# A change to a kernel

A Trainium2 kernel in raw Bass. Each change is traced through the code before it is run; then its result is given, and at the end why.

## The inputs

From the reference program:

~~~python
kernel_name = 'mk_gnn_ffn_d1_gnn_r8_95a2b8'
~~~

The reference program's inputs, by name, type and shape:

~~~text
x: float32 [12500, 256]
src: int32 [200000]
dst: int32 [200000]
edge_weight: float32 [200000]
L0_gnn_eps: float32 [1]
L0_gnn_W1: float32 [256, 256]
L0_gnn_b1: float32 [256]
L0_gnn_g1: float32 [256]
L0_gnn_be1: float32 [256]
L0_gnn_W2: float32 [256, 256]
L0_gnn_b2: float32 [256]
L0_gnn_g2: float32 [256]
L0_gnn_be2: float32 [256]
L0_ffn_W1: float32 [256, 1024]
L0_ffn_b1: float32 [1024]
L0_ffn_Wg: float32 [1024, 8]
L0_ffn_bg: float32 [8]
L0_ffn_Wd: float32 [8, 1024, 256]
L0_ffn_bd: float32 [8, 256]
~~~

## The kernel

This version passes the check below. Parts that the changes do not touch are left out, as marked.

~~~python
from contextlib import ExitStack
import concourse.bass as bass
from concourse import mybir
F32 = mybir.dt.float32
F32R = mybir.dt.float32r
F16 = mybir.dt.float16
BF16 = mybir.dt.bfloat16
I32 = mybir.dt.int32
ALU = mybir.AluOpType
ACT = mybir.ActivationFunctionType
AX = mybir.AxisListType
P = 128
N = 12500
E = 200000
D = 256
DH = D // P
# ... lines 17 to 19 left out
EPS = 1e-5
CH = 4
CN = CH * P
NCH = -(-N // CN)
NPAD = NCH * CN
LAST = NCH - 1
# ... lines 26 to 41 left out
ROW = D + 4
ROW_ID = D
ROW_W = D + 1
# ... lines 45 to 59 left out
PAY_GATE = HID + D
# ... lines 61 to 76 left out
        self.eng, self.sem = eng, sem
# ... lines 78 to 81 left out
    def link(self, ins):
        self.n += 1
        ins.then_inc(self.sem, 1)
        self.eng.wait_ge(self.sem, self.n)
ROOT_GUESS = float(0x5F3759DF)
def inverse_root(dve, steps, v, root, work, variance):
    steps.link(dve.tensor_scalar(v, variance, EPS, None, ALU.add))
    steps.link(dve.tensor_scalar(root.bitcast(I32), v.bitcast(I32), 1, None, ALU.arith_shift_right))
    steps.link(dve.tensor_scalar(root.bitcast(I32), root.bitcast(I32), -1.0, ROOT_GUESS, ALU.mult, ALU.add))
    for _ in range(3):
        steps.link(dve.scalar_tensor_tensor(work, root, -0.5, root, ALU.mult, ALU.mult))
        steps.link(dve.tensor_tensor(work, work, v, ALU.mult))
        steps.link(dve.scalar_tensor_tensor(root, work, 1.5, root, ALU.add, ALU.mult))
# ... lines 95 to 97 left out
    def sb(self, name, shape, dt=F32):
        return self.ctx.enter_context(self.nc.sbuf_tensor(f"{self.phase}_{name}", shape, dt))
    def ps(self, name, shape, dt=F32):
        return self.ctx.enter_context(self.nc.psum_tensor(f"{self.phase}_{name}", shape, dt))
    def sem(self, name):
        return self.ctx.enter_context(self.nc.semaphore(f"{self.phase}_{name}"))
def later(i, by):
    return not isinstance(i, int) or i >= by
# ... lines 106 to 108 left out
        self.after = m.sb("after", [P, P], BF16)
        self.rev = m.sb("rev", [P, NE])
        self.ones16 = m.sb("ones16", [P, P], BF16)
        self.line = m.sb("line", [P, P])
        self.eps1 = m.sb("eps1", [P, 1])
        self.flag = m.sb("flag", [P, 1], I32)
        self.starts = m.sb("starts", [1, NB], I32)
        self.steps = m.sem("steps")
        self.pe_turn = m.sem("pe_turn")
        self.act_turn = m.sem("act_turn")
        self.dve_turn = m.sem("dve_turn")
        self.pool_turn = m.sem("pool_turn")
        self.sp_turn = m.sem("sp_turn")
class Edges:
    def __init__(self, m):
        self.of_bucket = m.sb("of_bucket", [P, NB, 2], BF16)
        self.of_row = m.sb("of_row", [P, P, 2], BF16)
        self.of_slot = m.sb("of_slot", [P, QJ, 2], BF16)
        self.of_run = m.sb("of_run", [P, RUNS], F16)
        self.run = m.sb("run", [P, QS])
        self.down = m.sb("down", [P, 1])
        self.ident16 = m.sb("ident16", [P, P], BF16)
        self.ones = m.sb("ones", [P, P])
        self.below = m.sb("below", [P, P])
        self.change = m.sb("change", [P, P])
        self.rank = m.sb("rank", [P, P], BF16)
        self.only = m.sb("only", [P, BATCH - 1 + P], BF16)
        self.spread = m.sb("spread", [P, BATCH, P], F16)
        self.far = m.sb("far", [P, 1])
        self.bucket = m.sb("bucket", [P, NG, GT], BF16)
        self.vals = m.sb("vals", [P, NG, T2, VALS, 2], BF16)
        self.row = m.sb("row", [P, NG, GT], BF16)
        self.slot = m.sb("slot", [P, NG * T2, VALS, 2], BF16)
        self.dest = m.sb("dest", [P, NG, QS], I32)
        self.run_node = m.sb("run_node", [P, NG, QS])
        self.first = m.sb("first", [NB, NG])
        self.bases = m.sb("bases", [1, NG], I32)
    def bucket_pairs(self, i):
        return self.bucket[:, ds(i, 1), :].rearrange("p o (a u) -> p (o a) u", u=2)
def sort_edges(nc, c, k, x, src, dst, weight, gnn_eps, plain):
    with ExitStack() as ctx:
# ... lines 150 to 158 stand in the diff
        eps_in = m.sb("eps_in", [P, 1])
        hot = m.sb("hot", [P, BATCH, T2, NB, 2], BF16)
        least = m.sb("least", [NG, 1])
        most = m.sb("most", [NG, 1])
        strange = m.sb("strange", [NG, 1])
        ramp = m.sb("ramp", [P, P], I32)
        line = m.sb("line", [P, P], I32)
        down = m.sb("down", [P, 1], I32)
        rev = m.sb("rev", [P, NE], I32)
        of_bucket = m.sb("of_bucket", [P, NB, 2], I32)
        of_row = m.sb("of_row", [P, P, 2], I32)
        of_run = m.sb("of_run", [P, RUNS], I32)
        run = m.sb("run", [P, QS], I32)
        only = m.sb("only", [P, BATCH - 1 + P], I32)
        equal = m.sb("equal", [P, P])
        tiles = m.sb("tiles", [BATCH, T2, NB, 2])
        pairs = m.sb("pairs", [BATCH, T2, NB])
        upto = m.sb("upto", [BATCH, T2 + 1, NB])
        offset = m.sb("offset", [P, T2, NB, 2], F16)
        need_i = m.sb("need_i", [BATCH, NB], I32)
        need = m.sb("need", [BATCH, NB])
        base = m.sb("base", [BATCH, NB])
        place = m.sb("place", [P, BATCH, GT])
        where = m.sb("where", [P, BATCH, GT], I32)
        part = m.sb("part", [P, BATCH, GT], I32)
        runs = m.sb("runs", [NB, NG])
        runsT = m.sb("runsT", [NG, NB])
        earlier = m.sb("earlier", [NB, NG])
        total = m.sb("total", [NB, 1])
        start = m.sb("start", [NB, 1])
        at = m.sb("at", [NB, NG])
        moved = m.sb("moved", [NB, NG])
        moves = m.sb("moves", [NB, NG, 4], BF16)
        widest = m.sb("widest", [NB, 1])
        edge = m.sb("edge", [NB, NG])
        bad = m.sb("bad", [NB, 1])
        reached = m.sb("reached", [NB, 2, RUNS], BF16)
        dest = m.sb("dest", [P, NG, QS])
        raised = m.sb("raised", [P, 1])
        banks = m.ps("banks", [P, 2, 8, PITCH])
        ranks, counts = banks[:, 0], banks[:, 1]
        turned = banks.rearrange("p s (b h) f -> p s b (h f)", h=2)
        wide = counts.rearrange("p b f -> p (b f)").rearrange("p (g c) -> p g c", c=16)
        quarters = wide[:, 0:NG, :].rearrange("p g (q v) -> p g q v", v=4)
        raw = hot[:].rearrange("p g a b u -> p (g a b u)")
        nsrc, ndst, nw, nbits, nf = (raw[0:NG, 2 * GE * n:2 * GE * (n + 1)].bitcast(dt)
                                     for n, dt in enumerate((I32, I32, F32, I32, F32)))
        flat = raw[0:NG, 10 * GE:16 * GE].rearrange("p (a e) -> p a e", a=1 + VALS)
        spread = raw[:, 16 * GE:16 * GE + 2 * BATCH * P].bitcast(I32).rearrange("p (a m) -> p a m", a=BATCH)
        x_in = [m.sem(f"x_in{s}") for s in range(2)]
        edge_in = m.sem("edge_in")
        bases_in = m.sem("bases_in")
        eps_sem = m.sem("eps_in")
        pads_set = m.sem("pads_set")
# ... lines 213 to 219 stand in the diff
        stored = [m.sem(f"stored{s}") for s in range(2)]
        flat_ready = m.sem("flat_ready")
        col_done = m.sem("col_done")
        col_kept = m.sem("col_kept")
        hot_ready = m.sem("hot_ready")
        counted = m.sem("counted")
        need_ready = m.sem("need_ready")
        need_turned = m.sem("need_turned")
        runs_ready = m.sem("runs_ready")
        first_done = m.sem("first_done")
        offset_ready = m.sem("offset_ready")
        ranked = m.sem("ranked")
        reduced = m.sem("reduced")
        asked = m.sem("asked")
        answered = m.sem("answered")
        reached_ready = m.sem("reached_ready")
        placed = m.sem("placed")
        steps_sem = c.steps
        pe_turn = c.pe_turn
        act_turn = c.act_turn
        dve_turn = c.dve_turn
        COLS = 1 + VALS
        MOST = 96
        HALVES = ((0, 4), (4, T2))
        def chunk(t, i):
            return t[ds(i * CN, CN), :].rearrange("(j p) f -> p j f", p=P)
        with nc.Block() as block:
            @block.sync
            def _(sp):
                full = (NG - 1) * GE
                for to, a in ((nsrc, src), (ndst, dst), (nw, weight)):
                    sp.dma_start(to[0:MOST, :], a[0:MOST * GE].rearrange("(g e) -> g e", e=GE)).then_inc(edge_in, 16)
                sp.wait_ge(pads_set, 2)
                for to, a in ((nsrc, src), (ndst, dst), (nw, weight)):
                    sp.dma_start(to[MOST:NG - 1, :], a[MOST * GE:full].rearrange("(g e) -> g e", e=GE)).then_inc(edge_in, 16)
                    sp.dma_start(to[NG - 1:NG, 0:GLAST], a[full:E].rearrange("(o e) -> o e", o=1)).then_inc(edge_in, 16)
                sp.dma_start(ndst[NG - 1:NG, GLAST:GE],
                             dst[E - (GE - GLAST):E].rearrange("(o e) -> o e", o=1)).then_inc(edge_in, 16)
                def load(i, s):
                    sp.dma_start(xt[:, s, :, :], chunk(x, i)).then_inc(x_in[s], 16)
                def store(i, s):
                    sp.wait_ge(xn_ready, i + 1)
                    sp.dma_start(chunk(plain, i), xn[:, s]).then_inc(stored[s], 16)
# ... lines 263 to 270 left out
                with sp.Fori(1, LAST // 2, 1) as i:
                    for s in range(2):
                        sp.wait_ge(xn_ready, 2 * i + s - 1)
                        load(2 * i + s, s)
                        store(2 * i + s - 2, s)
                sp.wait_ge(slot_set, 1)
                full = (N - LAST * CN) // P
                part = (N - LAST * CN) % P
                sp.dma_start(xt[:, 0, 0:full, :],
                             x[LAST * CN:LAST * CN + full * P, :].rearrange("(j p) f -> p j f", p=P)).then_inc(x_in[0], 16)
                sp.dma_start(xt[0:part, 0, full, :], x[N - part:N, :]).then_inc(x_in[0], 16)
                for i in range(LAST - 2, NCH):
                    store(i, i % 2)
                sp.wait_ge(bases_in, 32)
                for s in range(2):
                    sp.wait_ge(stored[s], 16 * (LAST // 2 + 1 - s))
            @block.gpsimd
            def _(pool):
                pool.iota(ramp[:], [[1, P]], base=0, channel_multiplier=-1).then_inc(iotas, 1)
                pool.iota(line[:], [[1, P]], base=0, channel_multiplier=0).then_inc(iotas, 1)
                pool.iota(down[:], [[0, 1]], base=0, channel_multiplier=1).then_inc(iotas, 1)
                pool.iota(rev[:], [[-1, NE]], base=NE, channel_multiplier=0).then_inc(iotas, 1)
                pool.iota(of_bucket[:], [[1, NB], [0, 2]], base=0, channel_multiplier=0).then_inc(iotas, 1)
                pool.iota(of_row[:], [[1, P], [0, 2]], base=0, channel_multiplier=0).then_inc(iotas, 1)
                pool.iota(of_run[:], [[1, RUNS]], base=0, channel_multiplier=0).then_inc(iotas, 1)
                pool.iota(run[:], [[P, QS]], base=0, channel_multiplier=1).then_inc(iotas, 1)
                pool.iota(only[:], [[1, BATCH - 1 + P]], base=1 - BATCH, channel_multiplier=0).then_inc(iotas, 1)
                pool.wait_ge(iotas, 9)
                pool.memset(nsrc[MOST:NG, :], NO_SOURCE).then_inc(pads_set, 1)
                pool.memset(nw[MOST:NG, :], 0.0).then_inc(pads_set, 1)
                pool.wait_ge(pads_set, 2)
                pool.iota(spread, [[1, BATCH], [0, P]], base=0, channel_multiplier=-1).then_inc(iotas, 1)
            @block.scalar
            def _(act):
                def keep_column(a):
                    act.wait_ge(col_done, a + 1)
                    for b in range(4):
                        tiles = min(4, GT - 4 * b)
                        from_ps = turned[:, a % 2, b, 0:tiles * NG].rearrange("p (a u g) -> p g a u", u=2, g=NG)
                        if a == 0:
                            to = k.bucket[:, :, 4 * b:4 * b + tiles].rearrange("p g (a u) -> p g a u", u=2)
                        else:
# ... lines 313 to 331 stand in the diff
                    turn(2 * i, 0, i)
                    turn(2 * i + 1, 1, i)
                turn(LAST, 0, LAST // 2)
                def reach(i, s):
                    if later(i, 2):
                        act.wait_ge(placed, i - 1)
                    act.activation(reached[:, s, :], k.of_run[0:NB, :], ACT.Sign, bias=edge[:, i:i + 1]).then_inc(reached_ready, 1)
                act.wait_ge(asked, 6)
                for n in range(NG):
                    reach(n, n % 2)
            @block.vector
            def _(dve):
                steps = Steps(dve, steps_sem)
                dve.wait_ge(iotas, 9)
                dve.tensor_scalar(c.ident[:], ramp[:], 0.0, None, ALU.is_equal)
                dve.tensor_scalar(k.ident16[:], ramp[:], 0.0, None, ALU.is_equal).then_inc(consts, 1)
                dve.tensor_scalar(c.after[:], ramp[:], 0.0, None, ALU.is_gt)
                dve.tensor_scalar(k.below[:], ramp[:], 0.0, None, ALU.is_gt)
# ... lines 350 to 355 stand in the diff
                steps.link(dve.memset(offset[:], 0.0))
                dve.tensor_copy(k.of_bucket[:], of_bucket[:])
                dve.tensor_copy(k.of_row[:], of_row[:])
                dve.tensor_copy(k.of_slot[:], of_row[:, 0:QJ, :])
                dve.tensor_copy(k.of_run[:], of_run[:])
                dve.tensor_copy(k.run[:], run[:])
                steps.link(dve.tensor_scalar(k.far[:], down[:], float(NBK), FAR, ALU.is_equal, ALU.mult))
                dve.tensor_scalar(k.only[:], only[:], 0.0, None, ALU.is_equal)
                steps.link(dve.tensor_scalar(equal[:], ramp[:], 1.0, None, ALU.is_equal))
                steps.link(dve.tensor_tensor(k.change[:], c.ident[:], equal[:], ALU.subtract))
                steps.link(dve.tensor_scalar(k.change[:], k.change[:], 0.5, None, ALU.mult))
                dve.scalar_tensor_tensor(k.change[:, 0:1], k.far[:], 0.5 / FAR, k.change[:, 0:1], ALU.mult, ALU.add)
                steps.link(dve.tensor_scalar(equal[:], c.ident[:], SCALE, None, ALU.mult))
                steps.link(dve.tensor_tensor(k.rank[:], equal[:], k.below[:], ALU.add))
                dve.wait_ge(edge_in, 16 * 10)
                steps.restart()
                steps.link(dve.tensor_scalar(nbits, nsrc, 7, None, ALU.arith_shift_right))
                dve.tensor_copy(flat[:, 0], nbits).then_inc(flat_ready, 1)
                steps.link(dve.tensor_scalar(nsrc, nsrc, P - 1, None, ALU.bitwise_and))
                steps.link(dve.tensor_copy(nf, ndst))
                dve.tensor_copy(flat[:, 2], nsrc)
                steps.link(dve.tensor_copy(least[:], nf[:, 0:1]))
                steps.link(dve.tensor_scalar(nf, nf, least[:, 0:1], None, ALU.subtract))
                dve.tensor_copy(flat[:, 1], nf).then_inc(flat_ready, 2)
                steps.link(dve.tensor_copy(flat[:, 3], nw))
                dve.sem_inc(flat_ready, 1)
                dve.tensor_reduce(most[:], nf, AX.X, ALU.max)
                steps.link(dve.tensor_reduce(least[:], nf, AX.X, ALU.min))
                steps.link(dve.tensor_tensor(nw, nw, flat[:, 3], ALU.subtract))
                steps.link(dve.tensor_copy(flat[:, 4], nw))
                dve.sem_inc(flat_ready, 1)
                steps.link(dve.tensor_tensor(nw, nw, flat[:, 4], ALU.subtract))
                steps.link(dve.tensor_copy(flat[:, 5], nw))
                dve.sem_inc(flat_ready, 1)
                dve.wait_ge(iotas, 10)
# ... lines 391 to 415 stand in the diff
                    dve.tensor_tensor(hot[:, n % BATCH], k.bucket_pairs(n).unsqueeze(2).to_broadcast([P, T2, NB, 2]),
                                      k.of_bucket[:].unsqueeze(1).to_broadcast([P, T2, NB, 2]),
# ... lines 418 to 424 stand in the diff
                    steps.restart()
                    mine = slice(b * BATCH, (b + 1) * BATCH)
                    dve.wait_ge(counted, (b + 1) * BATCH)
                    steps.link(dve.tensor_copy(tiles[:].rearrange("g a b u -> g a (b u)"), counts[0:BATCH, 0:T2, 0:2 * NB]))
                    steps.link(dve.tensor_tensor(pairs[:], tiles[:, :, :, 0], tiles[:, :, :, 1], ALU.add))
                    for a in range(T2):
                        steps.link(dve.tensor_tensor(upto[:, a + 1, :], upto[:, a, :], pairs[:, a, :], ALU.add))
                    steps.link(dve.tensor_scalar(need_i[:], upto[:, T2, :], float(RUN - 1), None, ALU.add))
                    steps.link(dve.tensor_scalar(need_i[:], need_i[:], 2, None, ALU.arith_shift_right))
                    dve.tensor_copy(need[:], need_i[:]).then_inc(need_ready, 1)
                    dve.wait_ge(need_turned, b + 1)
                    dve.tensor_copy(runs[:, mine], ranks[0:NB, 0, 0:BATCH]).then_inc(runs_ready, 1)
                    dve.wait_ge(first_done, b + 1)
                    dve.tensor_copy(k.first[:, mine], ranks[0:NB, 4, 0:BATCH])
                    steps.link(dve.tensor_scalar(base[:], ranks[0:BATCH, 2, 0:NB], float(RUN), 1.0 - SCALE, ALU.mult, ALU.add))
                    steps.link(dve.tensor_tensor(pairs[:], upto[:, 0:T2, :], base[:].unsqueeze(1).to_broadcast([BATCH, T2, NB]), ALU.add))
                    dve.tensor_copy(offset[0:BATCH, :, :, 0], pairs[:])
                    dve.tensor_tensor(offset[0:BATCH, :, :, 1], pairs[:], tiles[:, :, :, 0], ALU.add).then_inc(offset_ready, 1)
                def highest(n):
                    for h, (a0, a1) in enumerate(HALVES):
                        dve.wait_ge(ranked, 2 * n + h + 1)
                        dve.tensor_reduce(place[:, n % BATCH, 2 * a0:2 * a1].rearrange("p (a u) -> p a u", u=2),
                                          ranks[:, a0:a1, 0:2 * NB].rearrange("p a (b u) -> p a u b", u=2)[:, :, :, 0:NBK],
                                          AX.X, ALU.max).then_inc(reduced, 1)
                def slots(b):
                    steps.restart()
                    mine = slice(b * BATCH, (b + 1) * BATCH)
                    dve.wait_ge(reduced, 2 * (b + 1) * BATCH)
                    steps.link(dve.tensor_scalar(where[:], place[:], 0.0, -1.0, ALU.max, ALU.add))
                    steps.link(dve.tensor_scalar(part[:], where[:], 2, P - 1, ALU.arith_shift_right, ALU.bitwise_and))
                    steps.link(dve.tensor_copy(k.row[:, mine, :], part[:]))
                    steps.link(dve.tensor_scalar(part[:], where[:], 9, 2, ALU.arith_shift_right, ALU.logical_shift_left))
                    steps.link(dve.tensor_scalar(where[:], where[:], RUN - 1, None, ALU.bitwise_and))
                    steps.link(dve.tensor_tensor(part[:], part[:], where[:], ALU.bitwise_or))
                    steps.link(dve.tensor_copy(k.slot[:, b * BATCH * T2:(b + 1) * BATCH * T2], part[:].rearrange("p g (a u) -> p (g a) u", u=2)
                                               .unsqueeze(2).to_broadcast([P, BATCH * T2, VALS, 2])))
                def totals():
                    steps.restart()
                    steps.link(dve.tensor_scalar(edge[:], k.first[:], -1.0, 0.5, ALU.mult, ALU.add))
                    dve.sem_inc(asked, 1)
# ... lines 465 to 475 left out
                    dve.tensor_scalar(c.starts[:], ranks[0:1, 2, 0:NB], float(MAXRUNS), float(RUN), ALU.min, ALU.mult)
# ... lines 477 to 511 left out
                dve.tensor_scalar(k.run_node[:], quarters[:, :, :, 3], NB / 2 - 1.0, float(P), ALU.add, ALU.mult)
# ... lines 513 to 594 left out
def send_messages(nc, c, k, plain, messages):
    SLOTS = 4
    with ExitStack() as ctx:
# ... lines 598 to 606 left out
        window = m.sb("window", [P, SLOTS, D])
        parts = m.sb("parts", [P, 2, 2, D], F32R)
# ... lines 609 to 614 left out
        ps_msg = m.ps("ps_msg", [P, 2, RUN, D])
# ... lines 616 to 650 left out
        def is_last(i):
            return isinstance(i, int) and i == NG - 1
        with nc.Block() as block:
            @block.sync
            def _(sp):
                def group(i, s, turn):
# ... lines 657 to 667 left out
            def _(pool):
# ... lines 669 to 673 left out
                def group(i, s, turn):
# ... lines 675 to 687 left out
            def _(dve):
# ... lines 689 to 695 left out
                def slots_of(i, d):
# ... lines 697 to 704 left out
                    dve.tensor_tensor(
                        of_slot[:, d], in_slot[:],
                        k.vals[:, ds(i, 1), :, :, :].rearrange("p o a v u -> p (o a v) u").unsqueeze(2).to_broadcast(wide),
                        ALU.mult).then_inc(of_slot_ready, 1)
# ... lines 709 to 715 left out
                def meta(i, s, d, turn):
                    dve.wait_ge(found_ready, i + 1)
                    if later(i, SLOTS):
                        dve.wait_ge(sent[s], 16 * QS * turn)
# ... lines 720 to 731 left out
                def group(i, s, turn):
# ... lines 733 to 735 left out
                    if not isinstance(i, int) or i + 2 < NG:
                        rows_of(i + 2, s % 2)
                    picks(i, 1)
                    if not isinstance(i, int) or i + 2 < NG:
                        slots_of(i + 2, s % 2)
                    if not is_last(i):
                        meta(i + 1, (s + 1) % SLOTS, (s + 1) % 2, turn if s + 1 < SLOTS else turn + 1)
# ... lines 743 to 748 left out
            def _(pe):
# ... lines 750 to 772 left out
                def gather(i, s, turn, q):
# ... lines 774 to 784 left out
                def group(i, s, turn):
                    prev = (i - 1, (s - 1) % SLOTS, turn if s > 0 else turn - 1)
# ... lines 787 to 796 left out
                    gather(i, s, turn, 0)
                    gather(i, s, turn, 1)
# ... lines 799 to 804 left out
            def _(act):
                def keep(i, s, turn, q):
                    if q == 0 and later(i, SLOTS):
                        act.wait_ge(sent[s], 16 * QS * turn)
                    act.wait_ge(gathered, QS * i + q + 1)
                    act.activation(msg[:, s, q, :, 0:D], ps_msg[:, q % 2, :, :], ACT.Copy).then_inc(kept, 1)
                def take(i, d):
# ... lines 812 to 815 left out
                    act.activation(local[:, d, :], ps_found[:, 0:QJ], ACT.Copy).then_inc(local_ready, 1)
                    act.activation(found[:, d], ps_found[:, 0:SORTED].rearrange("p (v q) -> p v q", q=QJ), ACT.Copy).then_inc(found_ready, 1)
                def take_turned(i, d):
# ... lines 819 to 821 left out
                    act.activation(localT[0:QJ, d, :], ps_turned[0:QJ, 0:P], ACT.Copy).then_inc(localT_ready, 1)
                def high(i, s, turn):
                    act.wait_ge(window_in[s], 16 * (turn + 1))
# ... lines 825 to 827 left out
                    act.activation(parts[:, s % 2, 0, :], window[:, s, :], ACT.Copy).then_inc(high_ready, 1)
                def group(i, s, turn):
                    prev = (i - 1, (s - 1) % SLOTS, turn if s > 0 else turn - 1)
                    high(i, s, turn)
# ... lines 832 to 839 left out
                    keep(i, s, turn, 0)
                    keep(i, s, turn, 1)
# ... lines 842 to 847 left out
def collect(nc, c, src, dst, weight, plain, messages, hid):
    with ExitStack() as ctx:
# ... lines 850 to 853 left out
        own = m.sb("own", [P, 2, D])
        sums = m.sb("sums", [P, 2, D])
# ... lines 856 to 859 left out
        acc = m.sb("acc", [P, D])
        gathered = rows[:].rearrange("p s j f -> p (s j f)")[:, 0:GT * D].rearrange("p (t f) -> p t f", t=GT)
# ... lines 862 to 905 left out
        def own_sum(dve, s, first):
            return dve.scalar_tensor_tensor(sums[:, s, :], own[:, s, :], c.eps1[:, 0:1], first, ALU.mult, ALU.add)
# ... lines 908 to 911 left out
        def turned_sums(s):
            return ps_turned[:, s, 0:D].rearrange("p (h n) -> p h n", h=DH)
        with nc.Block() as block:
# ... lines 915 to 962 left out
            def _(dve):
# ... lines 964 to 967 left out
                def finish(b, s, uses):
# ... lines 969 to 975 left out
                    own_sum(dve, s, ps_sum[:, s, 0:D]).then_inc(sums_ready, 1)
                def bucket(b, u, i):
# ... lines 978 to 982 left out
                    for h, (j0, j1) in enumerate(HALVES):
# ... lines 984 to 987 left out
                        for j in range(j0, j1):
                            ins = dve.tensor_scalar(hot[:, j, :], nodes[:], rows[:, s, j, ROW_ID:ROW_ID + 1],
                                                    rows[:, s, j, ROW_W:ROW_W + 1], ALU.is_equal, ALU.mult)
# ... lines 991 to 993 left out
                def slow_bucket(b, u, i):
# ... lines 995 to 997 left out
                    def chunk(e, final):
# ... lines 999 to 1008 left out
                        for t in range(GT):
                            ins = dve.tensor_scalar(hot[:, t, :], nodes[:], source[:, t:t + 1], w_col[:, t:t + 1],
                                                    ALU.is_equal, ALU.mult)
# ... lines 1012 to 1014 left out
                        steps.link(dve.tensor_tensor(acc[:], acc[:], ps_sum[:, 0, 0:D], ALU.add))
# ... lines 1016 to 1025 left out
            def _(pe):
                general = pe.value_load(c.flag[0:1, 0:1], min_val=0, max_val=1)
                def turn(b, s):
                    pe.wait_ge(sums_ready, b + 1)
                    if later(b, 2):
                        pe.wait_ge(kept, b - 1)
                    turn_sums(pe, s).then_inc(turned, 1)
                def bucket(b, u, i):
                    s = u % 2
                    for h, (j0, j1) in enumerate(HALVES):
# ... lines 1036 to 1038 left out
                        for j in range(j0, j1):
                            ins = pe.matmul(ps_sum[:, s, 0:D], hot[:, j, :], rows[:, s, j, 0:D],
                                            start=(j == 0), stop=(j == CJ - 1))
                        ins.then_inc(added, 1)
                        if h == 0 and later(b, 1):
                            turn(b - 1, 1 - s)
                def slow_bucket(b, u, i):
                    def chunk(e, final):
                        pe.wait_ge(chunk_hot, 1)
                        pe.sem_clear(chunk_hot)
                        for t in range(GT):
                            ins = pe.matmul(ps_sum[:, 0, 0:D], hot[:, t, :], gathered[:, t, :], start=(t == 0), stop=(t == GT - 1))
# ... lines 1051 to 1057 left out
                with pe.Else():
                    all_buckets(pe, bucket)
                    turn(NBK - 1, (NBK - 1) % 2)
            @block.scalar
            def _(act):
                general = act.value_load(c.flag[0:1, 0:1], min_val=0, max_val=1)
                def bucket(b, u, i):
                    act.wait_ge(turned, b + 1)
                    act.sem_inc(act_turn, 1)
                    act.activation(place(i, u), turned_sums(u % 2), ACT.Copy).then_inc(kept, 1)
                def slow_bucket(b, u, i):
                    act.wait_ge(bucket_turned, 1)
                    act.sem_clear(bucket_turned)
                    act.activation(place(i, u), turned_sums(0), ACT.Copy).then_inc(bucket_kept, 1)
# ... lines 1072 to 1075 left out
def linear(nc, c, w1, b1, g1, be1, w2, b2, g2, be2, hid, scale, shift):
    with ExitStack() as ctx:
        m = Memory(nc, ctx, "lin")
        hT = m.sb("hT", [P, 2, DH, CN])
        w_sb = m.sb("w_sb", [P, 2, DH, D])
        vec = m.sb("vec", [P, 2, 3, DH])
        stats = m.sb("stats", [P, DH, NCH, 6])
        mv = m.sb("mv", [P, DH, 2])
        std = m.sb("std", [P, DH])
# ... lines 1085 to 1092 left out
        var_ready = m.sem("var_ready")
        std_ready = m.sem("std_ready")
        norm_ready = m.sem("norm_ready")
# ... lines 1096 to 1101 left out
        with nc.Block() as block:
# ... lines 1103 to 1110 left out
            def _(dve):
                steps = Steps(dve, steps_sem)
                def records(i, base):
                    dve.wait_ge(hid_ready, DH * (base + i + 1))
                    dve.sem_inc(dve_turn, 1)
                    nodes = N - LAST * CN if isinstance(i, int) and i == LAST else CN
                    for h in range(DH):
                        ins = dve.bn_stats(stats[:, h, ds(i, 1), :].rearrange("p o r -> p (o r)"), columns(i, h)[:, 0:nodes])
                    return ins
                def affine(a, sc, sh, base):
# ... lines 1121 to 1123 left out
                    for h in range(DH):
                        ins = dve.bn_aggr(mv[:, h, :], stats[:, h, :, :].rearrange("p c r -> p (c r)"))
                    steps.link(ins)
                    dve.tensor_scalar(tmp[:], mv[:, :, 1], EPS, None, ALU.add).then_inc(var_ready, 1)
                    dve.wait_ge(std_ready, a + 1)
                    steps.link(dve.reciprocal(tmp[:], std[:]))
                    steps.link(dve.tensor_tensor(sc[:], tmp[:], vec[:, a, 1, :], ALU.mult))
                    steps.link(dve.tensor_tensor(tmp[:], mv[:, :, 0], sc[:], ALU.mult))
                    steps.link(dve.tensor_tensor(sh[:], vec[:, a, 2, :], tmp[:], ALU.subtract))
                    dve.sem_inc(norm_ready, 1)
                dve.wait_ge(params_in, 16 * 2 * (1 + 3 * DH))
                for a, (sc, sh) in enumerate(((sc1, sh1), (scale, shift))):
# ... lines 1136 to 1169 left out
            def _(act):
                act.wait_ge(params_in, 16 * 2 * (1 + 3 * DH))
                def keep_first(i, s):
                    act.wait_ge(hid_done, DH * (i + 1))
                    act.sem_inc(act_turn, 1)
                    for o in range(DH):
                        act.activation(columns(i, o), ps_h[:, s, o, :], ACT.Identity,
                                       bias=vec[:, 0, 0, o:o + 1]).then_inc(hid_ready, 1)
                def keep_second(i, s):
                    for o in range(DH):
                        act.wait_ge(hid_done, DH * (NCH + i) + o + 1)
                        act.sem_inc(act_turn, 1)
                        act.activation(columns(i, o), ps_h[:, s, o, :], ACT.Identity,
                                       bias=vec[:, 1, 0, o:o + 1]).then_inc(hid_ready, 1)
                def norm(i, s):
                    act.wait_ge(hid_done, DH * (NCH + i - 1))
                    act.sem_inc(act_turn, 1)
                    for h in range(DH):
                        ins = act.activation(hT[:, s, h, :], columns(i, h), ACT.Relu,
                                             scale=sc1[:, h:h + 1], bias=sh1[:, h:h + 1])
# ... lines 1190 to 1196 left out
                act.wait_ge(var_ready, 1)
                act.activation(std[:], tmp[:], ACT.Sqrt).then_inc(std_ready, 1)
                act.wait_ge(norm_ready, 1)
# ... lines 1200 to 1206 left out
                act.wait_ge(var_ready, 2)
                act.activation(std[:], tmp[:], ACT.Sqrt).then_inc(std_ready, 1)
def gate(nc, c, x, w1, b1, wg, bg, wd, hid, expert_w, scale, shift, regions, ends):
    with ExitStack() as ctx:
# ... lines 1211 to 1222 left out
        turns = m.sb("turns", [P, CH * D])
        out2 = turns[:].rearrange("p (k n) -> p k n", k=DH)
        xn = turns[:].rearrange("p (j f) -> p j f", j=CH)
        xt = m.sb("xt", [P, CH, D])
        x2 = m.sb("x2", [P, 2, CH, D])
# ... lines 1228 to 1230 left out
        stats = m.sb("stats", [P, CH, 6])
        mv = m.sb("mv", [P, CH, 2])
        rstd = m.sb("rstd", [P, CH, 1])
        var = m.sb("var", [P, CH, 1])
# ... lines 1235 to 1252 left out
        ps_x = m.ps("ps_x", [P, CH, D])
# ... lines 1254 to 1261 left out
        x_in = m.sem("x_in")
# ... lines 1263 to 1269 left out
        xn_ready = m.sem("xn_ready")
# ... lines 1271 to 1297 left out
        def later(i, by=1):
            return not isinstance(i, int) or i >= by
        def is_last(i):
            return isinstance(i, int) and i == LAST
        with nc.Block() as block:
            @block.sync
            def _(sp):
                def load(i):
                    if later(i):
                        sp.wait_ge(residual_ready, i)
                    sp.dma_start(xt[:, 0, :], x[ds(i * CN, P), :]).then_inc(x_in, 16)
                    if is_last(i):
                        part = N - LAST * CN - P
                        sp.dma_start(xt[0:part, 1, :], x[N - part:N, :]).then_inc(x_in, 16)
                    else:
                        sp.dma_start(xt[:, 1:CH, :], x[ds(i * CN + P, CN - P), :].rearrange("(j p) f -> p j f", p=P)).then_inc(x_in, 16)
# ... lines 1314 to 1332 left out
            def _(pool):
# ... lines 1334 to 1346 left out
                def chunk(i, s, before):
                    if later(i):
                        send(i - 1, 1 - s)
                    if later(i, 2):
                        pool.wait_ge(sent[s], 16 * CH * before)
                    pool.wait_ge(residual_ready, i + 1)
                    pool.sem_inc(pool_turn, 1)
                    pool.tensor_copy(pay[:, s, :, PAY_X:PAY_X + D], x2[:, s]).then_inc(x2_copied, 1)
# ... lines 1355 to 1359 left out
            def _(act):
                act.wait_ge(params_in, 16 * PARAMS)
                def second_output(i):
# ... lines 1363 to 1365 left out
                    for k in range(DH):
                        ins = act.activation(out2[:, k, :], hid[:, ds(i, 1), k, :].rearrange("p o n -> p (o n)"), ACT.Relu,
                                             scale=scale[:, k:k + 1], bias=shift[:, k:k + 1])
                    ins.then_inc(out2_ready, 1)
                def keep_xnT(i, s):
                    act.wait_ge(xn_turned, i + 1)
                    act.activation(xnT_hi[:, s], ps_x[:].rearrange("p c f -> p (c f)").rearrange("p (k n) -> p k n", k=DH),
                                   ACT.Copy).then_inc(xnT_hi_ready, 1)
                def keep_logits(i):
# ... lines 1375 to 1378 left out
                    act.activation(gT[:], ps_g[0:2 * NE, :], ACT.Copy).then_inc(logit_kept, 1)
                def chunk(i, s, before):
                    if not is_last(i):
                        second_output(i + 1)
                    for k in range(KC):
                        act.wait_ge(h_done, KC * i + k + 1)
                        act.sem_inc(act_turn, 1)
                        act.activation(act_h[:, k % 2, :], ps_h[:, k % 2, :], ACT.Gelu, bias=b_sb[:, k:k + 1])
                        act.activation(act_hi[:, k % 2, :], ps_h[:, k % 2, :], ACT.Gelu, bias=b_sb[:, k:k + 1]).then_inc(h_ready, 1)
# ... lines 1388 to 1396 left out
            def _(dve):
# ... lines 1398 to 1413 left out
                def residual(i, s):
                    dve.wait_ge(x_in, 32 * (i + 1))
# ... lines 1416 to 1418 left out
                    steps.link(dve.tensor_tensor(x2[:, s], xt[:], ps_x[:], ALU.add))
                    dve.sem_inc(residual_ready, 1)
                def moments(i, s):
                    for j in range(CH):
                        ins = dve.bn_stats(stats[:, j, :], x2[:, s, j, :])
                    steps.link(ins)
                    for j in range(CH):
                        ins = dve.bn_aggr(mv[:, j, :], stats[:, j, :])
                    steps.link(ins)
                    inverse_root(dve, steps, var[:, :, 0], rstd[:, :, 0], half[:], mv[:, :, 1])
                def normalise(i, s):
                    if later(i):
                        dve.wait_ge(xn_turned, i)
                    for j in range(CH):
                        ins = dve.tensor_scalar(xn[:, j, :], x2[:, s, j, :], mv[:, j, 0:1],
                                                rstd[:, j, 0:1], ALU.subtract, ALU.mult)
                    ins.then_inc(xn_ready, 1)
# ... lines 1436 to 1445 left out
                def keep_back(i, s, k, before):
                    if k == 0 and later(i, 2):
                        dve.wait_ge(sent[s], 16 * CH * before)
                    dve.wait_ge(back_done, KC * i + k + 1)
                    dve.tensor_copy(pay[:, s, :, k * P:(k + 1) * P], ps_b[:, k % 2, :, :]).then_inc(back_ready, 1)
                def choose(i, s):
# ... lines 1452 to 1457 left out
                    steps.link(dve.scalar_tensor_tensor(key[:], gates, 0.0, c.rev[:].unsqueeze(1).to_broadcast(wide),
                                                        ALU.is_ge, ALU.mult))
                    steps.link(dve.tensor_reduce(best[:], key[:], AX.X, ALU.max))
                    steps.link(dve.tensor_tensor(chosen[:], key[:], best[:].unsqueeze(2).to_broadcast(wide), ALU.is_equal))
                    if is_last(i):
                        steps.link(dve.tensor_scalar(real[:], token[:], float(N), None, ALU.is_lt))
                        steps.link(dve.tensor_tensor(chosen[:], chosen[:], real[:].unsqueeze(2).to_broadcast(wide), ALU.mult))
                    dve.tensor_tensor(chosen16[:], chosen[:], sign[:].unsqueeze(1).to_broadcast(wide), ALU.mult).then_inc(chosen_ready, 1)
                    steps.link(dve.tensor_scalar(token[:], token[:], float(CN), None, ALU.add))
                def find_places(i, s):
                    dve.wait_ge(place_done, i + 1)
                    steps.link(dve.tensor_tensor(place[:], ps_place[:, 0:CH, :], first[:].unsqueeze(1).to_broadcast(wide), ALU.add))
                    steps.link(dve.tensor_tensor(place[:], place[:], chosen[:], ALU.mult))
                    if is_last(i):
                        steps.link(dve.tensor_reduce(where[:], place[:], AX.X, ALU.add))
                        steps.link(dve.tensor_scalar(real[:], real[:], -1.0, 1.0, ALU.mult, ALU.add))
                        steps.link(dve.tensor_tensor(real[:], real[:], stray[:], ALU.mult))
# ... lines 1475 to 1480 left out
                def chunk(i, s, before):
                    steps.restart()
                    for k in range(KC):
                        if k > 0:
                            keep_back(i, s, k - 1, before)
# ... lines 1486 to 1488 left out
                        if not is_last(i):
                            if k == RESIDUAL_AT:
                                residual(i + 1, 1 - s)
                            if k == MOMENTS_AT:
                                moments(i + 1, 1 - s)
# ... lines 1494 to 1504 left out
                moments(0, 0)
# ... lines 1506 to 1512 left out
                steps.link(dve.tensor_scalar(sign[:], sign[:], 0.5 * (P - 1), -0.5 * (P - 1), ALU.mult, ALU.add))
                steps.link(dve.tensor_tensor(ends[:], first[:], sign[:], ALU.add))
            @block.tensor
            def _(pe):
# ... lines 1517 to 1525 left out
                def turn_xn(i):
                    pe.wait_ge(xn_ready, i + 1)
                    flat = ps_x[:].rearrange("p c f -> p (c f)")
                    for k in range(DH):
                        for j in range(CH):
                            ins = pe.transpose(flat[:, k * CN + j * P:k * CN + (j + 1) * P], xn[:, j, k * P:(k + 1) * P], c.ident[:])
# ... lines 1532 to 1568 left out
                def chunk(i, s, before):
# ... lines 1570 to 1603 left out
def experts(nc, c, w_sb, bd, regions, ends, out):
    SLOTS = 6
    with ExitStack() as ctx:
        m = Memory(nc, ctx, "exp")
        w_lo = m.sb("w_lo", [P, NE, KC, D], F32R)
        b_sb = m.sb("b_sb", [P, NE, D])
        w_hi = m.sb("w_hi", [P, NE, KC, D], F32R)
# ... lines 1611 to 1631 left out
        res = m.sb("res", [P, 2, D])
# ... lines 1633 to 1647 left out
        total_ready = m.sem("total_ready")
# ... lines 1649 to 1669 left out
        def later(i, by):
            return not isinstance(i, int) or i >= by
        with nc.Block() as block:
            @block.sync
            def _(sp):
# ... lines 1675 to 1682 left out
                def tile(i, u, turn):
# ... lines 1684 to 1690 left out
            def _(pool):
# ... lines 1692 to 1694 left out
                def tile(i, u, turn):
# ... lines 1696 to 1705 left out
            def _(act):
                for e in range(NE):
                    act.activation(w_hi[:, e], w_sb[:, e], ACT.Copy).then_inc(w_hi_ready, 1)
                for n in range(2 * NE):
                    if n >= 2:
                        act.wait_ge(w_split, n - 1)
                    act.activation(part(n), half_of(w_sb, n), ACT.Copy).then_inc(part_ready, 1)
                def tile(i, u, turn):
# ... lines 1714 to 1717 left out
                    act.activation(hT_hi[:, s], ps_t[:, s], ACT.Copy).then_inc(hT_hi_ready, 1)
                    if later(i, 2):
                        act.wait_ge(res_ready, i - 1)
                    act.activation(expd[:, s, :], pay[:, u % SLOTS, PAY_GATE:PAY_GATE + NE], ACT.Exp,
                                   accum_out=total[:, s, :]).then_inc(total_ready, 1)
                all_tiles(act, tile)
            @block.vector
            def _(dve):
# ... lines 1726 to 1732 left out
                steps.link(dve.tensor_tensor(cum[:], cum[:], sign[:], ALU.mult))
# ... lines 1734 to 1741 left out
                steps.link(dve.tensor_tensor(offset[:], offset[:], sign[:], ALU.mult))
                steps.link(dve.scalar_tensor_tensor(offset[:], offset[:], float(P), first[:], ALU.mult, ALU.add))
# ... lines 1744 to 1746 left out
                steps.link(dve.tensor_scalar(row[:], expert[:], float(NE), float(NOWHERE), ALU.is_equal, ALU.mult))
                for e in range(NE):
                    way = float(P) if e % 2 == 0 else float(-P)
                    steps.link(dve.tensor_scalar(past[:], tile_f[:], way, offset[:, e:e + 1], ALU.mult, ALU.add))
                    steps.link(dve.scalar_tensor_tensor(past[:], expert[:], float(e), past[:], ALU.is_equal, ALU.mult))
# ... lines 1752 to 1766 left out
                def tile(i, u, turn):
                    s = u % 2
                    steps.restart()
                    if not isinstance(i, int) or i + 1 < TTILES:
# ... lines 1771 to 1773 left out
                    if later(i, 2):
                        dve.wait_ge(out_done[s], 16 * (3 * turn + u // 2))
                    dve.sem_inc(dve_turn, 1)
                    steps.link(dve.tensor_tensor(res[:, s, :], ps_y[:, s, 0:D], b_sb[:, ds(e, 1), :].rearrange("p o f -> p (o f)"), ALU.add))
                    dve.tensor_copy(token[:, s, :], pay[:, u % SLOTS, PAY_TOKEN:PAY_TOKEN + 1])
                    dve.wait_ge(total_ready, i + 1)
                    dve.sem_inc(dve_turn, 1)
                    steps.link(dve.reciprocal(prob[:, s, :], total[:, s, :]))
                    dve.scalar_tensor_tensor(res[:, s, :], res[:, s, :], prob[:, s, :],
                                             pay[:, u % SLOTS, PAY_X:PAY_X + D], ALU.mult, ALU.add).then_inc(res_ready, 1)
# ... lines 1784 to 1786 left out
            def _(pe):
# ... lines 1788 to 1790 left out
                def turn_tile(i, u, turn):
                    s = u % 2
                    pe.wait_ge(pay_in[u % SLOTS], 16 * (turn + 1))
# ... lines 1794 to 1798 left out
                def multiply(i, s):
# ... lines 1800 to 1803 left out
                    for k in range(KC):
                        for h, w in ((hT_hi, w_hi), (hT_hi, w_lo), (hT_lo, w_hi)):
                            ins = pe.matmul(ps_y[:, s, 0:D], h[:, s, k, :], w[:, ds(e, 1), k, :].rearrange("p o f -> p (o f)"),
# ... lines 1807 to 1820 left out
def gnn_ffn(nc, x, src, dst, edge_weight, gnn_eps, gnn_w1, gnn_b1, gnn_g1, gnn_be1, gnn_w2, gnn_b2, gnn_g2, gnn_be2,
            ffn_w1, ffn_b1, ffn_wg, ffn_bg, ffn_wd, ffn_bd, out):
    plain = nc.dram_tensor("node_rows", [NPAD, D], F32).ap()
    messages = nc.dram_tensor("messages", [(MAXRUNS + CAPR) * RUN, ROW], F32).ap()
    regions = nc.dram_tensor("regions", [REGION_ROWS, PAY], F32).ap()
    with ExitStack() as whole:
        m = Memory(nc, whole, "all")
        c = Constants(m)
        ends = m.sb("ends", [P, NE], I32)
        scale = m.sb("scale", [P, DH])
# ... lines 1831 to 1835 left out
        with ExitStack() as ctx:
            nodes = Memory(nc, ctx, "nodes").sb("hid", [P, NCH, DH, CN])
            hid = nodes[:]
            expert_w = hid.rearrange("p c h n -> p (c h n)")[:, 0:NE * KC * D].rearrange("p (e k f) -> p e k f", e=NE, k=KC)
            collect(nc, c, src, dst, edge_weight, plain, messages, hid)
            linear(nc, c, gnn_w1, gnn_b1, gnn_g1, gnn_be1, gnn_w2, gnn_b2, gnn_g2, gnn_be2, hid, scale, shift)
            gate(nc, c, x, ffn_w1, ffn_b1, ffn_wg, ffn_bg, ffn_wd, hid, expert_w, scale, shift, regions, ends)
# ... lines 1843 to 1846 left out
def kernel(**inputs):
# ... lines 1848 to 1856 left out
    args.append(nc.dram_tensor("out_0_dram", [N, D], F32, kind="ExternalOutput").ap())
    gnn_ffn(nc, *args)
    return _run(nc, [arrays], core_ids=[0]).results[0]["out_0_dram"]
~~~

## The check

Each version is built for the chip and then run in the instruction-level simulator with its race detector on. The run must end, and the outputs must be finite and agree with the reference within bounds. A version can fail by a data race, a semaphore race, a deadlock, NaN or inf, wrong values, a read of memory that it has not written, or a refusal by the build. The simulator fills memory that was never written with NaN and refuses most reads of bytes that still belong to an earlier tile.

## Change 1, to the kernel above

~~~diff
--- before.py
+++ after.py
@@ -150,9 +150,10 @@
         m = Memory(nc, ctx, "sort")
         xt = m.sb("xt", [P, 2, CH, D])
         xn = m.sb("xn", [P, 2, CH, D])
-        stats = m.sb("stats", [P, CH, 6])
-        mv = m.sb("mv", [P, 2, CH, 2])
-        var = m.sb("var", [P, CH, 1])
+        total_x = m.sb("total_x", [P, 2, CH, 1])
+        mean = m.sb("mean", [P, 2, CH, 1])
+        squares = m.sb("squares", [P, 2, CH, 1])
+        eps = m.sb("eps", [P, 1])
         std = m.sb("std", [P, 2, CH, 1])
         rstd = m.sb("rstd", [P, 2, CH, 1])
         lift = m.sb("lift", [P, 2, CH, 1])
@@ -213,7 +214,10 @@
         slot_set = m.sem("slot_set")
         iotas = m.sem("iotas")
         consts = m.sem("consts")
-        var_ready = m.sem("var_ready")
+        eps_set = m.sem("eps_set")
+        total_ready = m.sem("total_ready")
+        mean_ready = m.sem("mean_ready")
+        squares_ready = m.sem("squares_ready")
         std_ready = m.sem("std_ready")
         norm_ready = m.sem("norm_ready")
         xn_ready = m.sem("xn_ready")
@@ -313,19 +317,30 @@
                             to = k.vals[:, :, 2 * b:2 * b + tiles // 2, a - 1, :]
                         ins = act.activation(to, from_ps, ACT.Copy)
                     ins.then_inc(col_kept, 1)
-                def turn(i, s, before):
-                    act.wait_ge(var_ready, i + 1)
-                    act.activation(std[:, s], var[:], ACT.Sqrt).then_inc(std_ready, 1)
-                    act.wait_ge(norm_ready, i + 1)
+                def totals_of(i, s, before):
                     if later(i, 2):
                         act.wait_ge(stored[s], 16 * before)
                         act.sem_inc(act_turn, 1)
+                    act.wait_ge(x_in[s], 16 * (before + 1 + (isinstance(i, int) and i == LAST)))
+                    for j in range(CH):
+                        ins = act.activation(xn[:, s, j, :], xt[:, s, j, :], ACT.Copy, accum_out=total_x[:, s, j, :])
+                    ins.then_inc(total_ready, 1)
+                def turn(i, s, before):
+                    totals_of(i, s, before)
+                    act.wait_ge(mean_ready, i + 1)
+                    for j in range(CH):
+                        ins = act.activation(xn[:, s, j, :], xt[:, s, j, :], ACT.Square, bias=mean[:, s, j, :], accum_out=squares[:, s, j, :])
+                    ins.then_inc(squares_ready, 1)
+                    act.wait_ge(squares_ready, i + 1)
+                    act.activation(std[:, s], squares[:, s], ACT.Sqrt, scale=1.0 / D, bias=eps[:, 0:1]).then_inc(std_ready, 1)
+                    act.wait_ge(norm_ready, i + 1)
                     for j in range(CH):
                         ins = act.activation(xn[:, s, j, :], xt[:, s, j, :], ACT.Identity,
                                              scale=rstd[:, s, j, 0:1], bias=lift[:, s, j, 0:1])
                     ins.then_inc(xn_ready, 1)
                 for a in range(COLS):
                     keep_column(a)
+                act.wait_ge(eps_set, 1)
                 turn(0, 0, 0)
                 turn(1, 1, 0)
                 with act.Fori(1, LAST // 2, 1) as i:
@@ -350,6 +365,7 @@
                 dve.tensor_copy(c.line[:], line[:])
                 dve.tensor_copy(k.down[:], down[:])
                 dve.tensor_copy(c.rev[:], rev[:])
+                dve.memset(eps[:], EPS).then_inc(eps_set, 1)
                 dve.memset(c.ones16[:], 1.0)
                 dve.memset(k.ones[:], 1.0)
                 dve.memset(upto[:, 0, :], 0.0)
@@ -391,25 +407,19 @@
                 dve.tensor_scalar(k.spread[:], spread, 0.0, None, ALU.is_equal)
                 steps.link(dve.tensor_scalar(most[:], most[:], float(P - 1), None, ALU.is_gt))
                 steps.link(dve.scalar_tensor_tensor(strange[:], least[:], 0.0, most[:], ALU.is_lt, ALU.add))
-                def moments(i, s):
+                def means(i, s):
                     steps.restart()
                     if i == LAST:
-                        dve.wait_ge(xn_ready, LAST)
+                        dve.wait_ge(xn_ready, LAST - 1)
                         dve.memset(xt[:, 0], 0.0).then_inc(slot_set, 1)
-                    dve.wait_ge(x_in[s], 16 * (i // 2 + 1 + (i == LAST)))
-                    for j in range(CH):
-                        last = dve.bn_stats(stats[:, j, :], xt[:, s, j, :])
-                    steps.link(last)
-                    for j in range(CH):
-                        last = dve.bn_aggr(mv[:, s, j, :], stats[:, j, :])
-                    steps.link(last)
-                    dve.tensor_scalar(var[:], mv[:, s, :, 1:2], EPS, None, ALU.add).then_inc(var_ready, 1)
+                    dve.wait_ge(total_ready, i + 1)
+                    dve.tensor_scalar(mean[:, s], total_x[:, s], -1.0 / D, None, ALU.mult).then_inc(mean_ready, 1)
                 def scales(i, s):
                     dve.wait_ge(std_ready, i + 1)
                     if i >= 2:
                         dve.wait_ge(xn_ready, i - 1)
                     steps.link(dve.reciprocal(rstd[:, s], std[:, s]))
-                    dve.scalar_tensor_tensor(lift[:, s], mv[:, s, :, 0:1], -1.0, rstd[:, s], ALU.mult, ALU.mult).then_inc(norm_ready, 1)
+                    dve.tensor_tensor(lift[:, s], mean[:, s], rstd[:, s], ALU.mult).then_inc(norm_ready, 1)
                 def buckets(n):
                     if n >= BATCH:
                         dve.wait_ge(ranked, 2 * (n - BATCH + 1))
@@ -418,7 +428,7 @@
                                       ALU.is_equal).then_inc(hot_ready, 1)
                     i, phase = divmod(n, 4)
                     if i < NCH and phase == 0:
-                        moments(i, i % 2)
+                        means(i, i % 2)
                     if i < NCH and phase == 2:
                         scales(i, i % 2)
                 def offsets(b):
~~~

### Trace

1. Hunks in order. Hunk 1: `stats`, `mv` and `var` go; `total_x`, `mean` and `squares`, each [P, 2, CH, 1], and `eps` [P, 1] come. Hunk 2: `var_ready` goes; `eps_set`, `total_ready`, `mean_ready` and `squares_ready` come. Hunk 3: ScalarE gains `totals_of`, a Square pass and a Sqrt with scale and bias; the `stored` wait moves earlier and an `x_in` wait arrives; `eps_set` is awaited once. Hunk 4: VectorE memsets `eps`. Hunk 5: `moments` becomes `means`, the last wait on `xn_ready` changes from LAST to LAST - 1, and `lift` comes from `mean`. Hunk 6: the call is renamed.

2. Constants: CN = 512, NCH = 25, LAST = 24. The new buffers hold 32 + 32 + 32 + 4 = 100 bytes per partition; the removed ones held 96 + 64 + 16 = 176. Space does not grow in data bytes. Semaphores grow by three in this phase. The new names differ from the printed `total`, `eps_in` and `totals`. Lines 477 to 511 are left out, so a leftover use of `mv` there cannot be examined.

3. Are the operands legal? `xn[:, s, j, :]` and `xt[:, s, j, :]` are [P, 256] fp32 in SBUF. `total_x[:, s, j, :]`, `mean[:, s, j, :]` and `squares[:, s, j, :]` are [P, 1]. The Trainium skill's page "ScalarE: Activation LUTs" gives ACTIVATE as func(scale * in + bias), with per-partition pointer operands and an accumulator output; Copy, Square and Sqrt are functions of that engine. Copy takes no pointer bias here. The Sqrt works on [P, CH, 1] on both sides with an immediate scale. All are fp32.

4. Does the accumulator start fresh at each instruction? The expert code gives `accum_out=total[:, s, :]` over reused slots with no printed clear, and takes the reciprocal as the softmax denominator. That use needs one instruction's sum only. The four sums per chunk go to four separate columns, so no instruction needs another's remainder.

5. Arithmetic. `mean` holds -sum/256. Square computes (x - mean)^2 and sums it. Sqrt takes sum/256 + EPS. The removed code took a population variance from `bn_aggr` and added EPS, the same quantity. `lift` was -mean * rstd; the new product of `mean` (already negative) and `rstd` is equal. The sign is right.

6. `x_in` counts. `turn(0, 0, 0)` waits for x_in[0] >= 16, `turn(1, 1, 0)` for x_in[1] >= 16. In the loop at i = 5, chunk 10 waits for 96: loads 0, 2, 4, 6, 8, 10 are six. Chunk 11 likewise has six on slot 1. At i = 11, chunk 22 waits for 192, which is twelve loads. For chunk 24, before = 12 and the bool adds one: 16 * 14 = 224 = 192 plus two final DMAs. Could a later load fill an earlier count? Load j + 2 is issued only after `xn_ready` reaches j + 1, which follows the wait for chunk j. The first two loads lie in left-out lines 263 to 270. The full counts are met by the right loads.

7. `xn` is now scratch as well as result. The Copy of chunk i would overwrite chunk i - 2 while it is being stored, were it not for `act.wait_ge(stored[s], 16 * before)`, now ahead of the Copy. Chunk 10 waits for 80, the stores 0, 2, 4, 6, 8; chunk 24 waits for 192, twelve stores through 22. The store of chunk i itself waits for `xn_ready` i + 1, which only the Identity pass gives, so scratch values never reach DRAM.

8. ScalarE neighbours. Copy to Square on the same `xn` bytes: `mean_ready` i + 1 comes after VectorE saw `total_ready` i + 1, attached to the last Copy. That engine's queue is strict FIFO by the Trainium skill's page "PSUM — Partial Sum Buffer", so the earlier three Copies precede it. Square to Sqrt is a same-engine read after write of accumulator outputs, the stale case warned of on the page "VectorE: DVE Perf Modes"; `act.wait_ge(squares_ready, i + 1)` stands between. Sqrt to Identity passes through `std_ready` and `norm_ready`.

9. Slot reuse. `total_x[:, s]` is rewritten at chunk i after `mean_ready` i - 1, so its reader is finished. `mean[:, s]` is rewritten after `total_ready` i + 1, by which time Square(i - 2) and the lift of i - 2 have completed through `norm_ready`. `squares[:, s]` is rewritten after `norm_ready` i - 1, downstream of its Sqrt. `std[:, s]` is rewritten after the reciprocal of i - 2 was linked. For `rstd` and `lift`, `scales` keeps `dve.wait_ge(xn_ready, i - 1)`. In `scales`, does `lift` read a `mean` still in flight? The `std_ready` wait depends on `mean_ready`, so the write has completed.

10. `eps`: `dve.memset(eps[:], EPS).then_inc(eps_set, 1)` precedes everything that feeds `flat`, and ScalarE waits for it once before `turn(0, 0, 0)`. It is never rewritten. The first Sqrt reads written bytes.

11. The changed wait at the end. `means(24, 0)` waits for `xn_ready` >= 23, that is chunk 22, the last user of `xt` slot 0. Chunk 23 uses slot 1, so waiting less is safe. The memset raises `slot_set`, SP then loads rows into slot 0, and ScalarE waits for 224 before reading. All four j columns are written: j = 0 whole, j = 1 on 84 partitions, the rest zeros. The memset reaches the reader through `slot_set` and `x_in`.

12. Can the new VectorE wait on ScalarE close a cycle? `means(i)` at n = 4i waits for `totals_of(i)`, behind `turn(i - 1)`, which needs `scales(i - 1)` at n = 4i - 2, already issued. `totals_of(i)` also needs store i - 2; SP issues it after load i, both on `xn_ready` i - 1. At chunk 24, SP waits for `slot_set`, which needs chunk 22 finished; chunk 22 needs stores 0 to 20, eleven, the last issued at i = 11, s = 0. SP then issues the two loads and store 22, giving 224 and 192. At the start, ScalarE finishes its columns first; these rest on `flat_ready`, raised before the buckets. No PE wait enters the chunk chain. No cycle appears.

13. `steps.restart()` in `means` now has no links before `scales`. Every earlier link waits for its own count, so the restart meets no outstanding step; its body is left out. `scales` links one reciprocal and waits for it.

14. Weighing: counts, slots, sign and order all close. The riskiest new access is the Copy that uses `xn[:, s]` as scratch while an older store may read it; `act.wait_ge(stored[s], 16 * before)` closes it. Left-out lines leave some doubt. The forecast is that the version should pass.

Verdict before the run: it passes the check (chance of passing: 88 in 100).

### Result

The version passed the check.

## Why change 1 passed

A near version failed with a semaphore race:

~~~text
SemaphoreRace: The program ends on core 0 but no engine of the core is ordered after these semaphore increments. Wait for each on core 0 before the program ends (a plain Pool drain also waits for Pool's own DMAs):
  semaphore $106 sort_x_in0: SP (I-117) (incremented it to 224)
~~~

From that version to this one:

~~~diff
--- before.py
+++ after.py
@@ -327,4 +327,5 @@
                     ins.then_inc(total_ready, 1)
                 def turn(i, s, before):
+                    totals_of(i, s, before)
                     act.wait_ge(mean_ready, i + 1)
                     for j in range(CH):
@@ -338,10 +339,7 @@
                                              scale=rstd[:, s, j, 0:1], bias=lift[:, s, j, 0:1])
                     ins.then_inc(xn_ready, 1)
-                    if not isinstance(i, int) or i < LAST:
-                        totals_of(i + 1, 1 - s, before + s)
                 for a in range(COLS):
                     keep_column(a)
                 act.wait_ge(eps_set, 1)
-                totals_of(0, 0, 0)
                 turn(0, 0, 0)
                 turn(1, 1, 0)
~~~

It could most easily have broken at the last chunk's input. Chunk 24 alone arrives by two DMAs, so `x_in[0]` must reach 16 * 14 = 224. The extra count comes from `(isinstance(i, int) and i == LAST)`, which holds only when `i` is a Python integer. Here `totals_of(i, s, before)` is called inside `turn`, and the last call is `turn(LAST, 0, LAST // 2)`: `i` is 24, `before` is 12, and ScalarE waits for 224.

The near version called `totals_of(i + 1, 1 - s, before + s)` one chunk ahead. Chunk 24's totals were then traced inside the `Fori` body from `turn(2 * i + 1, 1, i)`. There the chunk number is a loop expression, the extra term is false, and the last trip, i = 11, waits for 16 * (12 + 1) = 208. Nothing waited for the last increment, which matches the message: `sort_x_in0`, SP, "incremented it to 224".

The message gives the rule broken: every DMA's increment must be ordered before the program ends. The code gives the wrong count. The DMA page adds that two DMAs sharing a semaphore may fill an intermediate count, so 208 would not prove either landed. The simulator pass settles nothing about the chip.

The trace in hindsight. The forecast was right. Step 6 decided it: it recounted 16 * 14 = 224 for chunk 24 and used the fact that the bool adds one there. Steps 7 and 11 support it with the store count 192 and the 84 rows of the second final load. One sentence of step 12 is too strong: "No PE wait enters the chunk chain". `buckets(n)` runs `dve.wait_ge(ranked, 2 * (n - BATCH + 1))` ahead of `means` and `scales`, and `ranked` guards the PSUM `ranks`, so VectorE's part of the chain does wait for PE's work. That wait stood there before the change, and the passing run shows that it closed no cycle. The result settles, for the simulator, the doubts over left-out lines: a leftover use of `mv` in step 2, the first two loads in step 6, and the body of `restart` in step 13. Step 4 inferred from the expert code that accumulation starts fresh; the matching outputs support that. Step 8 took completion order of the first three Copies from a strict FIFO queue; its order on a chip was not run.

To carry over. When a wait count depends on `isinstance(i, int)` and the last index, check for every call whether that index reaches it as a Python integer or as a loop expression, above all when the call is moved one chunk ahead out of a peeled last trip.
